# Expert-routed gated projection and quantised gated feed-forward over sorted tokens

A Trainium2 kernel in raw Bass, and a series of changes to it. Each change is traced through the code, then its result is given.

TensorE one-hot matmuls sort the tokens by expert, and GpSimd gathers their rows into `xs` by indirect DMA. A walk over `STEPS` pairs of tile and expert follows: rows are normalised, split into high and low halves, multiplied by the expert matrix in `M` (`product_z`), gated (`product_h`), transposed (`turn_h`), multiplied back (`product_y`) and added to `xs` (`add_expert`). During the walk the first `EARLY` weight slabs in `W8` are rounded; a second phase runs the gate, up and down products and scatters the rows. Eight PSUM banks are shared by hand, so `Z[0]`, `Z[1]` and `HT` reuse banks that held `MT_FIRST` during setup. Each engine runs its own program, and named semaphores with explicit counts are all that orders one engine against another.

## The inputs

The reference program's inputs, by name, type and shape:

~~~text
x: float32 [4, 512, 512]
itok_BxS_13_99985: int32 [4, 512]
ctx_2048: float32 [4, 512, 512]
g_xattn: float32 [1]
g_ffn: float32 [1]
L0_ffn_gate_w: float32 [512, 1536]
L0_ffn_up_w: float32 [512, 1536]
L0_ffn_down_w: float32 [1536, 512]
L0_ffn_gate_scale: float32 [1536]
L0_ffn_up_scale: float32 [1536]
L0_ffn_down_scale: float32 [512]
~~~

## The kernel

This version passes the check below. Parts that the changes do not touch are left out, as marked.

~~~python
from contextlib import ExitStack
import concourse.bass as bass
from concourse import mybir
F32, F16, BF16, I32 = mybir.dt.float32, mybir.dt.float16, mybir.dt.bfloat16, mybir.dt.int32
ALU = mybir.AluOpType
ACT = mybir.ActivationFunctionType
AX = mybir.AxisListType
RMAX = bass.bass_isa.ReduceOp.max
ds = bass.ds
P = 128
LN_EPS = 1e-5
VOCAB, EXPERTS = 25000, 4
PER_EXPERT = VOCAB // EXPERTS
X_SCALE = 2.0 ** 11
POW2_MASK = 0x7F800000
FP8_STEP = 2.0 ** 20
FP8_FLOOR = FP8_STEP * 2.0 ** -6 * (1 + 2.0 ** -19)
def build(nc, x, token_ids, ctx, g_xattn, g_ffn, gate_w, up_w, down_w, gate_scale, up_scale, down_scale, out):
    B, S, D = x.shape
    TOK = B * S
    TILES = TOK // P
    E = ctx.shape[0]
    KC = D // P
    INNER = gate_w.shape[1]
    IC = INNER // P
    STEPS = TILES + E - 1
    GROUPS = TOK // 512
    TPG = TILES // GROUPS
    SLABS = 3 * IC
    EARLY = 21
    EARLY_NORMS = 18
    LATE_ORDER = ("g2", "d3", "g3", "d4", "g4", "g5", "d5", "g6", "g7", "d6", "d7", "d8", "d9", "d10", "d11")
    TURNS = {25: 11, 27: 12, 29: 13, 31: 14, 33: 15}
# ... lines 34 to 37 left out
    ROUNDS = TILES + STATS1_LEAD + STATS2_LAG
    PER_WORD = 8
    WORDS = -(-STEPS // PER_WORD)
# ... lines 41 to 48 left out
    with ExitStack() as stack:
        def sb(name, shape, dt):
            return stack.enter_context(nc.sbuf_tensor(name, shape, dt))
        def sem(name):
            return stack.enter_context(nc.semaphore(name))
        xs = sb("xs", [P, TILES, D], F32)
        M = sb("M", [P, E, 2, KC, 512], F16)
# ... lines 56 to 160 left out
        f_scale = sb("f_scale", [P, IC], F32)
        f_inv = sb("f_inv", [P, IC], F32)
        gate_mul = sb("gate_mul", [P, IC], F32)
        up_mul0 = sb("up_mul0", [P, IC], F32)
        up_mul = sb("up_mul", [P, IC], F32)
        bank = [stack.enter_context(nc.psum_tensor(f"bank{i}", [P, 512], F32)) for i in range(8)]
        Z = [bank[0], bank[5]]
        XT = [bank[2], bank[4]]
        HT, Y, M0_SUM, SMALL = bank[1], bank[3], bank[4], bank[6]
        MT_FIRST = [bank[5], bank[7], bank[0], bank[1]]
        ACC = [bank[0], bank[1], bank[2], bank[3]]
        GATE = [bank[5], bank[7]]
        UP = [bank[6], bank[4]]
        M_SUM = 192
        consts = sem("consts")
        ids_in = sem("ids_in")
        params_in = sem("params_in")
        dsc_in = sem("dsc_in")
        ctx_in = [sem(f"ctx_in{e}") for e in range(E)]
        w_in = [sem(f"w_in{i}") for i in range(4)]
        sort_v = sem("sort_v")
        onehot_done = sem("onehot_done")
        counts_done = sem("counts_done")
        rank_read = sem("rank_read")
# ... lines 185 to 193 left out
        walk_done = sem("walk_done")
        scales_done = sem("scales_done")
        tanh_done = sem("tanh_done")
        gates_done = sem("gates_done")
        dsb_done = sem("dsb_done")
        ssq_done = sem("ssq_done")
        msum_done = sem("msum_done")
        mchain = sem("mchain")
        mscale_done = sem("mscale_done")
        mT_done = sem("mT_done")
        mhi_done = sem("mhi_done")
        stats_done = sem("stats_done")
        aggregated = sem("aggregated")
        mv_done = sem("mv_done")
        ln_chain = sem("ln_chain")
        ln_done = sem("ln_done")
        ys_done = sem("ys_done")
        step_hot_done = sem("step_hot_done")
        step_sel_done = sem("step_sel_done")
# ... lines 213 to 272 left out
        N_CONSTS = 17
        def expert_rows(e):
            if e < 2:
                return cs[:, e]
            return X2[:, KC * e:KC * e + KC].rearrange("p t a k i -> p t (a k i)").bitcast(F32)
        def expert_split(e):
            first = 12 + 2 * KC * (e - 1)
            return W8[:, first:first + 2 * KC, :].rearrange("p n i -> p (n i)").bitcast(F16).rearrange(
                "p (r a i) -> p r a i", r=KC, a=2)
        def slab_tile(g, t):
            v = X2[:, g * TPG + t] if isinstance(g, int) else X2[:, ds(g * TPG + t, 1)]
            pat = "p a k i -> p (a k i)" if isinstance(g, int) else "p t a k i -> p (t a k i)"
            return v.rearrange(pat).bitcast(F32)
        def x2_part(tile, part):
            return X2[:, tile, part]
        def x2_row(tile, part):
            return x2rows[:, tile % 2, part * D:(part + 1) * D]
        def x2_landed(engine, tile):
            for slot in range(2):
                engine.wait_ge(x2T_in[slot], 16 * ((tile - slot) // 2 + 1))
        def x_tile(tile, part, k):
            if isinstance(tile, int):
                return X2[:, tile, part, k, :]
            return X2[:, ds(tile, 1), part, k, :].rearrange("p t i -> p (t i)")
        def x2_group(g, part, k):
            if isinstance(g, int):
                return X2[:, g * TPG:(g + 1) * TPG, part, k, :]
            return X2[:, ds(g * TPG, TPG), part, k, :]
        def slab_slot(n):
            return n % 4
        def slab_turn(n):
            return sum(slab_slot(m) == slab_slot(n) for m in range(n + 1))
        def slab_before(n):
            return max((m for m in range(n) if slab_slot(m) == slab_slot(n)), default=None)
        def gu_slab(a, k):
            n = 2 * KC * a + k
            return n if n < EARLY_NORMS else EARLY + LATE_ORDER.index(f"g{k}")
        def down_slab(c):
            return EARLY_NORMS + c if EARLY_NORMS + c < EARLY else EARLY + LATE_ORDER.index(f"d{c}")
        def walk_words(engine):
            engine.wait_ge(walk_done, 1)
            return [None] * WORDS
        def load_word(engine, words, i):
            words[i] = engine.value_load(walk[0:1, i:i + 1], min_val=0, max_val=4 ** PER_WORD - 1)
        def expert_of(words, s):
            return (words[s // PER_WORD] >> (2 * (s % PER_WORD))) & 3
        def quantised(lo):
            return 0 if lo < 2 or lo >= STEPS - 1 else 2 if lo in (7, 9, 12, 14, 16) else 1
        def first_slab(lo):
            return sum(quantised(i) for i in range(lo))
        def slot_of(n, lo, i):
            return slab_slot(n) if isinstance(n, int) else (first_slab(lo) + i) % 2
        def slabs_of(s, lo):
            return [s - lo + first_slab(lo) + i for i in range(quantised(lo))]
        def squared_of(s, lo):
            return [s - lo + first_slab(lo - 2) + i for i in range(quantised(lo - 2))] if lo < STEPS - 1 else []
        def is_last_unit(g, c):
            return isinstance(g, int) and g == GROUPS - 1 and c == IC - 1
        def half_tokens(i):
            return slice(i * 2 * P, (i + 1) * 2 * P)
        def fuse_part(g, c, part):
            return last_parts[:, part, :] if is_last_unit(g, c) else (fh, fl)[part][:, c % 2, :]
        def xs_tile(tile):
            if isinstance(tile, int):
                return xs[:, tile, :]
            return xs[:, ds(tile, 1), :].rearrange("p a d -> p (a d)")
        def ln_col(r, which, i):
            if isinstance(r, int):
                return ln_tab[:, r, which, i:i + 1]
            return ln_tab[:, ds(r, 1), which, i:i + 1].rearrange("p a i -> p (a i)")
# ... lines 343 to 376 left out
            def turn_x2(tile):
                sp.wait_ge(x2lo_done, tile + 1)
                sp.dma_start_transpose(X2[:, tile].rearrange("p a k i -> p (a k) i"),
                                       x2rows[:, tile % 2, :]).then_inc(x2T_in[tile % 2], 16)
# ... lines 381 to 396 left out
        def _(pool):
# ... lines 398 to 422 left out
            def last_hot(c):
                return g.tensor_scalar(row_hot[:, c, :], iota_q[:], row_f[:, c:c + 1], None, ALU.is_equal)
# ... lines 425 to 432 left out
            def gather(t, done):
                g.indirect_dma_start(out=xs[:, t, :], out_offset=None, in_=x_rows[:],
                                     in_offset=bass.IndirectOffsetOnAxis(ap=order[:, t:t + 1], axis=0)
                                     ).then_inc(done, 16)
# ... lines 437 to 464 left out
            def y_table(i, experts, steps):
# ... lines 466 to 486 left out
                pool.wait_ge(y_all_done, 1 + i)
                g.tensor_tensor(y_step[:, steps], mask[:, steps], y_all[:, steps], ALU.mult).then_inc(y_table_done, 1)
            def expert_low(e):
                pool.wait_ge(m_scaled, e - 1)
                for r in range(KC):
                    g.tensor_tensor(expert_split(e)[:, r, 1, :], expert_rows(e)[:, r, :], expert_split(e)[:, r, 0, :],
                                    ALU.subtract).then_inc(mlow_pool, 1)
            gather(0, gathered[0])
            gather(1, gathered[1])
# ... lines 496 to 509 left out
            def round_slab(n, slot):
# ... lines 511 to 515 left out
                dst = W8[:, n, :] if isinstance(n, int) else W8[:, ds(n, 1), :].rearrange("p a n -> p (a n)")
                g.tensor_tensor(dst, w_sum[:], w_big[:, slot], ALU.subtract).then_inc(q_done, 1)
            def ffn_norm(i, lo, hi):
                pool.wait_ge(b2_done, i + 1)
# ... lines 520 to 523 left out
            def x2_low(tile):
                pool.wait_ge(x2n_done, tile + 1)
                g.tensor_tensor(x2_row(tile, 1), x2n[:, tile % 2, :], x2_row(tile, 0),
                                ALU.subtract).then_inc(x2lo_done, 1)
            def step(s, lo):
                if lo >= X2_LAG:
                    x2_low(s - X2_LAG)
                if lo == 2:
                    round_slab(0, 0)
                ln_scalars(s + STATS1_LEAD, lo % 2, 0 if lo + STATS1_LEAD < TILES else 1,
                           2 if lo >= STATS2_LAG else 1)
                if lo == 0:
                    gather(8, gathered[5])
                    gather(9, gathered[5])
                    expert_low(2)
                if lo == 1:
                    y_table(1, E, slice(E - 1, STEPS))
                slabs = slabs_of(s, lo) if lo != 2 else []
                for i, n in enumerate(slabs):
                    if n == 12:
                        pool.wait_ge(m_ready, E)
                    round_slab(n, slot_of(n, lo, i))
                if 2 <= lo < 5:
                    for t in range(6 + 2 * lo, 8 + 2 * lo):
                        gather(t, gathered[6 if lo == 2 else 7])
                if lo == STEPS - 2:
                    ffn_norm(0, 0, 2 * KC)
# ... lines 551 to 558 left out
            for t in range(TILES):
# ... lines 560 to 566 left out
                g.indirect_dma_start(out=out_rows[:], out_offset=bass.IndirectOffsetOnAxis(
                    ap=order[:, t:t + 1], axis=0), in_=xs[:, t, :], in_offset=None).then_inc(stored, 16)
            pool.wait_ge(stored, 16 * TILES)
        @block.scalar
        def _(act):
            a = nc.scalar
            def squares(e, lo, hi, col, before):
                if lo == 0:
                    act.wait_ge(ctx_in[e], 16)
                if before:
                    act.wait_ge(ssq_done, before)
                first = SLABS - KC
                a.activation(W8[:, first + lo:first + hi, :].rearrange("p n i -> p (n i)"),
                             expert_rows(e)[:, lo:hi].rearrange("p r d -> p (r d)"), ACT.Square,
                             accum_out=part_ssq[:, col:col + 1]).then_inc(ssq_done, 1)
            def first_high():
                act.wait_ge(mscale_done, 1)
                for k in range(KC):
                    act.wait_ge(mT_done, k + 1)
                    a.activation(M[:, 0, 0, k, :], MT_FIRST[k][:], ACT.Identity,
                                 scale=m_scale[:, 0:1]).then_inc(mhi_done, 1)
            def expert_rows_high(e):
                act.wait_ge(mscale_done, 2 if e < E - 1 else 3)
                a.activation(expert_split(e)[:, :, 0, :], expert_rows(e), ACT.Copy,
                             scale=m_scale[:, e:e + 1]).then_inc(m_split, 1)
            def expert_rows_scaled(e):
                act.wait_ge(m_split, e)
                a.activation(expert_rows(e), expert_rows(e), ACT.Copy,
                             scale=m_scale[:, e:e + 1]).then_inc(m_scaled, 1)
            def normalise(tile):
                act.wait_ge(ln_done, tile + 1)
                if tile:
                    act.wait_ge(xT_done, tile)
                a.activation(xn[:], xs[:, tile, :], ACT.Identity, scale=ln_tab[:, tile, 0, 0:1],
                             bias=ln_tab[:, tile, 0, 1:2]).then_inc(xn_done, 1)
            def x_high(tile):
                act.wait_ge(xT_done, tile + 1)
                a.activation(x2_part(tile, 0), XT[tile % 2][:].rearrange("p (k i) -> p k i", k=KC),
                             ACT.Copy).then_inc(xhi_done, 1)
# ... lines 606 to 625 left out
            def scale_down(c):
                act.wait_ge(fscale_done, 1 + c // (2 * KC))
                act.wait_ge(q_done, down_slab(c) + 1)
                w = W8[:, down_slab(c), :]
                a.activation(w, w, ACT.Copy, scale=f_inv[:, c:c + 1]).then_inc(scaled, 1)
            act.wait_ge(consts, 1)
            a.activation(warm[:], zero[:, 0:1], ACT.Silu)
            squares(0, 0, KC, 0, 0)
            squares(1, 0, KC, 1, 1)
            first_high()
            squares(2, 0, KC // 2, 2, 2)
            normalise(0)
            act.wait_ge(params_in, 64)
            a.activation(tgx[:], gx[:], ACT.Tanh).then_inc(tanh_done, 1)
            a.activation(tgf[:], gf[:], ACT.Tanh).then_inc(tanh_done, 1)
            x_high(0)
            squares(2, KC // 2, KC, E, 3)
            normalise(1)
            def silu(s, lo):
                act.wait_ge(z_done, s + 1)
                if lo == 0:
# ... lines 647 to 657 left out
            def step(s, lo):
                if lo < 2 or lo in (3, 4):
                    x_high(s + 1)
                if lo < 2:
                    normalise(s + 2)
                if lo == 2:
                    expert_rows_high(2)
                    normalise(4)
                    expert_rows_scaled(2)
                    h_high(1, 1)
                if lo == 3:
                    expert_rows_high(3)
                silu(s, lo)
                if lo == 1:
                    x_high(3)
                if 5 <= lo < TILES - 1:
                    x_high(s + 1)
                if lo in (1, 3):
                    h_high(s - 1, lo - 1)
                if 3 <= lo < TILES - 2:
                    normalise(s + 2)
                if lo >= 4:
                    h_high(s - 1, lo - 1)
                if lo == 0:
                    expert_rows_high(1)
                if lo == 1:
                    squares(3, 0, KC, 3, 4)
                for n in slabs_of(s, lo):
                    slab_abs(n, slab_slot(n), slab_turn(n), slab_before(n))
                for n in squared_of(s, lo):
                    slab_square(n, n % 2, n)
                if lo >= NORM2_LAG:
                    normalise2(s - NORM2_LAG)
# ... lines 691 to 717 left out
            def late_abs(c):
                for n in range(EARLY + 2 * c, min(EARLY + 2 * c + 2, SLABS)):
                    slab_abs(n, slab_slot(n), slab_turn(n), slab_before(n))
# ... lines 721 to 766 left out
        def _(dve):
            v = nc.vector
            chained = [0]
            def link(ins, s_, count):
                count[0] += 1
                ins.then_inc(s_, 1)
                dve.wait_ge(s_, count[0])
            mcount = [0]
            def expert_scales(lo, hi):
                c = slice(lo, hi)
                dve.wait_ge(msum_done, 1 if lo == 0 else 2 if lo == 1 else 3)
                src = M0_SUM[:, 0:1] if lo == 0 else SMALL[:, M_SUM + lo:M_SUM + hi]
                link(v.tensor_scalar(m_sum[:, c], src, 2.0 ** -40, 2.0 ** 80,
                                     ALU.max, ALU.min), mchain, mcount)
                link(v.tensor_scalar(half_exp[:, c], m_sum[:, c].bitcast(I32), 24, None,
                                     ALU.arith_shift_right), mchain, mcount)
                link(v.tensor_scalar(m_exp[:, c], half_exp[:, c], -1.0, float(127 + 77), ALU.mult, ALU.add),
                     mchain, mcount)
                link(v.tensor_scalar(m_scale[:, c].bitcast(I32), m_exp[:, c], 23, None,
                                     ALU.logical_shift_left), mchain, mcount)
                link(v.reciprocal(m_inv[:, c], m_scale[:, c]), mchain, mcount)
                v.tensor_scalar(z_scale[:, c], m_inv[:, c], 1.0 / X_SCALE, None, ALU.mult)
                v.tensor_scalar(h_scale[:, c], m_scale[:, c], 2.0 ** -24 / X_SCALE, None, ALU.mult)
                v.tensor_tensor(m_inv2[:, c], m_inv[:, c], m_inv[:, c], ALU.mult).then_inc(mscale_done, 1)
            def expert_y_scales(i, lo, hi):
                c = slice(lo, hi)
                if i == 0:
                    dve.wait_ge(tanh_done, 2)
                    v.tensor_scalar(tgx24[:], tgx[:], 2.0 ** 24, None, ALU.mult).then_inc(gates_done, 1)
                    dve.wait_ge(gates_done, 1)
                dve.wait_ge(mscale_done, 2 + i)
                v.scalar_tensor_tensor(out=y_scale[:, c], in0=m_inv2[:, c], scalar=tgx24[:, 0:1], in1=m_inv[:, c],
                                       op0=ALU.mult, op1=ALU.mult).then_inc(ys_done, 1)
            def prepare(slot, lo, hi):
                v.scalar_tensor_tensor(out=prep[:, slot, lo:hi, 0], in0=mv[:, slot, lo:hi, 0], scalar=-1.0,
                                       in1=ln_mul[:, lo:hi, 0], op0=ALU.mult, op1=ALU.mult)
                v.scalar_tensor_tensor(out=prep[:, slot, lo:hi, 1], in0=mv[:, slot, lo:hi, 1], scalar=LN_EPS,
                                       in1=ln_mul[:, lo:hi, 1], op0=ALU.add, op1=ALU.mult).then_inc(mv_done, 1)
            dve.wait_ge(ids_in, 16)
            dve.wait_ge(consts, N_CONSTS)
            for j in range(1, E):
                ins = v.tensor_scalar(cge[:, j], ids[:], float((E - j) * PER_EXPERT), None, ALU.is_ge)
            link(ins, sort_v, chained)
            v.tensor_tensor(onehot[:], cge[:, 1:E + 1, :].rearrange("p e c -> p (e c)"),
                            cge[:, 0:E, :].rearrange("p e c -> p (e c)"), ALU.subtract).then_inc(onehot_done, 1)
            dve.wait_ge(counts_done, 1)
            total = SMALL[:, 64:128]
            link(v.tensor_tensor_scan(incl[:], ones64[:], total, 0.0, ALU.mult, ALU.add), sort_v, chained)
            link(v.tensor_tensor(base[:], incl[:], total, ALU.subtract), sort_v, chained)
            v.tensor_tensor(rank_e[:], SMALL[:, 0:64], base[:], ALU.add).then_inc(rank_read, 1)
            dve.wait_ge(rank_read, 1)
            link(v.tensor_tensor(rank_m[:], rank_e[:], onehot[:], ALU.mult), sort_v, chained)
# ... lines 819 to 826 left out
            v.tensor_tensor(tile_eq[:], iota_q[:, 0:TILES].unsqueeze(1).to_broadcast([P, TILES, TILES]),
                            tile_f[:].unsqueeze(2).to_broadcast([P, TILES, TILES]),
                            ALU.is_equal).then_inc(tile_eq_done, 1)
            for c in range(TILES - 3):
                ins = v.tensor_scalar(row_hot[:, c, :], iota_q[:], row_f[:, c:c + 1], None, ALU.is_equal)
                if c in (TILES // 2 - 1, TILES - 4):
                    ins.then_inc(row_hot_done, 1)
            def copy_order():
                dve.wait_ge(order_mm, 1)
                v.tensor_copy(order[:], SMALL[:, 128:128 + TILES]).then_inc(order_done, 1)
            copy_order()
            expert_scales(0, 1)
            def first_low(chunks):
                for k in chunks:
                    dve.wait_ge(mhi_done, k + 1)
                    ins = v.scalar_tensor_tensor(out=M[:, 0, 1, k, :], in0=MT_FIRST[k][:], scalar=m_scale[:, 0:1],
                                                 in1=M[:, 0, 0, k, :], op0=ALU.mult, op1=ALU.subtract)
                    if k == KC - 1:
                        ins.then_inc(m_ready, 1)
            dve.wait_ge(mscale_done, 1)
            def step_no(ins):
                ins.then_inc(sort_v, 1)
                chained[0] += 1
# ... lines 850 to 860 left out
            dve.wait_ge(sort_v, chained[0])
            dve.nop(nofuse=True).then_inc(e_of_done, 1)
            step_no(v.scalar_tensor_tensor(out=e_pairs[:], in0=e_of[:, 1::2], scalar=4.0, in1=e_of[:, 0::2],
                                           op0=ALU.mult, op1=ALU.add))
            dve.wait_ge(gathered[0], 16)
            v.bn_stats(stats[:, 0, 0, :], xs[:, 0, :]).then_inc(stats_done, 1)
            dve.wait_ge(sort_v, chained[0])
            step_no(v.scalar_tensor_tensor(out=e_quads[:], in0=e_pairs[:, 1::2], scalar=16.0, in1=e_pairs[:, 0::2],
                                           op0=ALU.mult, op1=ALU.add))
            dve.wait_ge(stats_done, 1)
            v.bn_aggr(mv[:, 0, 0, :], stats[:, 0, 0, :]).then_inc(aggregated, 1)
            dve.wait_ge(sort_v, chained[0])
            v.tensor_copy(e_words[:, 2:3], e_quads[:, 4:5])
            step_no(v.scalar_tensor_tensor(out=e_words[:, 0:2], in0=e_quads[:, 1:4:2], scalar=256.0,
                                           in1=e_quads[:, 0:3:2], op0=ALU.mult, op1=ALU.add))
            dve.wait_ge(aggregated, 1)
            prepare(0, 0, 1)
            dve.wait_ge(sort_v, chained[0])
            v.tensor_copy(walk[:], e_words[:]).then_inc(walk_done, 1)
            first_low(range(1, KC))
            def slab_big(n, slot):
                dve.wait_ge(abs_done, n + 1)
                v.tensor_scalar(w_big[:, slot], w_big[:, slot], FP8_FLOOR, None, ALU.max).then_inc(big_done, 1)
            def tile_stats(slot, which, tile):
                return v.bn_stats(stats[:, slot, which, :], xs_tile(tile))
            def aggregate(r, slot, lo, hi):
                dve.wait_ge(stats_done, r + 1)
                if not (isinstance(r, int) and r < STATS1_LEAD):
                    dve.wait_ge(ln_done, r - 1)
                dve.nop(nofuse=True)
                for i in range(lo, hi):
                    ins = v.bn_aggr(mv[:, slot, i, :], stats[:, slot, i, :])
                ins.then_inc(aggregated, 1)
                dve.wait_ge(aggregated, r + 1)
                dve.nop(nofuse=True)
                prepare(slot, lo, hi)
            def h_low(s, lo):
                dve.wait_ge(hhi_done, s + 1)
                v.tensor_tensor(hTl[:, lo % 2, :], HT[:], hTh[:, lo % 2, :], ALU.subtract).then_inc(hlo_done, 1)
            def x1_low(tile):
                dve.wait_ge(xhi_done, tile + 1)
                v.tensor_tensor(x2_part(tile, 1), XT[tile % 2][:].rearrange("p (k i) -> p k i", k=KC), x2_part(tile, 0),
                                ALU.subtract).then_inc(xlo_done, 1)
            dve.wait_ge(gathered[1], 32)
            tile_stats(1, 0, 1).then_inc(stats_done, 1)
            aggregate(1, 1, 0, 1)
            x1_low(0)
            def zh_tables(i, experts, steps):
                n = steps.stop - steps.start
                dve.wait_ge(mscale_done, 2 + i)
                dve.wait_ge(step_hot_done, 1)
                for part, scales in enumerate((z_scale, h_scale)):
                    ins = v.tensor_tensor(step_sel[:, part, 0:experts, steps], step_hot[:, 0:experts, steps],
                                          scales[:, 0:experts].unsqueeze(2).to_broadcast([P, experts, n]), ALU.mult)
                ins.then_inc(step_sel_done, 1)
                dve.wait_ge(step_sel_done, 1 + i)
                for part, table in enumerate((z_step, h_step)):
                    ins = v.tensor_reduce(table[:, steps], step_sel[:, part, 0:experts, steps].rearrange("p e s -> p s e"),
                                          AX.X, ALU.add)
                ins.then_inc(zh_tables_done, 1)
            def add_expert(s):
                dve.wait_ge(y_table_done, 1 if s < E - 1 else 2)
                dve.wait_ge(y_done, s + 1)
                dve.wait_ge(xn_done, min(s + 2, TILES))
                row = xs_tile((s - expert_of(words, s)) & (TILES - 1) if s else 0)
                v.scalar_tensor_tensor(out=row, in0=Y[:], scalar=y_step[:, s:s + 1], in1=row,
                                       op0=ALU.mult, op1=ALU.add).then_inc(x1_done, 1)
            fcount = [0]
            def norm_sums(norms, a0, a1):
                for a in range(a0, a1):
                    src = norms[:, (a - a0) * 2 * KC * KC:(a - a0 + 1) * 2 * KC * KC]
# ... lines 932 to 939 left out
            def ffn_norms(a0, a1):
                dve.wait_ge(norms_read, 1 + a0 // 2)
                c = slice(a0 * KC, a1 * KC)
                v.tensor_tensor(nn[:, c], col_ssq[:, 0, c], col_ssq[:, 1, c], ALU.mult)
                link(v.tensor_tensor(gu[:, c], gs[:, c], us[:, c], ALU.mult), fchain, fcount)
                link(v.tensor_tensor(gu2[:, c], gu[:, c], gu[:, c], ALU.mult), fchain, fcount)
                link(v.tensor_tensor(b2[:, c], nn[:, c], gu2[:, c], ALU.mult), fchain, fcount)
                v.tensor_scalar(b2c[:, c], b2[:, c], 1e-30, 1e38, ALU.max, ALU.min).then_inc(b2_done, 1)
# ... lines 948 to 955 left out
            def round_stats(s, lo):
                if lo < 8 and lo % 2 == 0:
                    dve.wait_ge(gathered[3 + lo // 2], 32)
                if lo == 8:
                    dve.wait_ge(gathered[7], 64)
                first, last = (0 if lo + STATS1_LEAD < TILES else 1), (2 if lo >= STATS2_LAG else 1)
                slot = lo % 2
                if first == 0:
                    ins = tile_stats(slot, 0, s + STATS1_LEAD)
                if last == 2:
                    dve.wait_ge(x1_done, s - 2)
                    ins = tile_stats(slot, 1, s - STATS2_LAG)
                ins.then_inc(stats_done, 1)
                aggregate(s + STATS1_LEAD, slot, first, last)
            def expert_low(e):
                dve.wait_ge(m_split, e)
                for r in range(0, KC, 2):
                    v.scalar_tensor_tensor(out=expert_split(e)[:, r:r + 2, 1, :], in0=expert_rows(e)[:, r:r + 2, :],
                                           scalar=m_scale[:, e:e + 1], in1=expert_split(e)[:, r:r + 2, 0, :],
                                           op0=ALU.mult, op1=ALU.subtract).then_inc(mlow_done, 2)
            def product_h(s, lo):
                dve.wait_ge(silu_done, s + 1)
                if lo == 0:
                    scale = h_scale[:, 0:1]
                else:
                    dve.wait_ge(zh_tables_done, 1 if lo < E - 1 else 2)
                    dve.wait_ge(hT_done, s)
                    scale = h_step[:, s:s + 1]
                v.scalar_tensor_tensor(out=h[:], in0=Z[lo % 2][:], scalar=scale, in1=silu_z[:],
                                       op0=ALU.mult, op1=ALU.mult).then_inc(h_done, 1)
            def hot_steps():
                v.tensor_tensor(step_hot[:], e_of[:, 0:STEPS].unsqueeze(1).to_broadcast([P, E, STEPS]),
                                iota_q[:, 0:E].unsqueeze(2).to_broadcast([P, E, STEPS]),
                                ALU.is_equal).then_inc(step_hot_done, 1)
            tile_stats(2, 0, 2).then_inc(stats_done, 1)
            aggregate(2, 2, 0, 1)
            words = walk_words(dve)
            load_word(v, words, 0)
            def step(s, lo):
                if lo < 2 or lo in (3, 4):
                    x1_low(s + 1)
                if lo == 4:
                    round_stats(3, 3)
                if lo == 0:
                    expert_scales(1, E - 1)
                    dve.wait_ge(gathered[2], 16)
                    tile_stats(3, 0, 3).then_inc(stats_done, 1)
                    aggregate(3, 3, 0, 1)
                if lo == 1:
                    expert_low(1)
                    h_low(0, 0)
                    round_stats(0, 0)
                    x1_low(3)
                if lo == 2:
                    round_stats(1, 1)
                    expert_scales(E - 1, E)
                    expert_y_scales(1, E - 1, E)
                    add_expert(0)
                if lo == 3:
                    expert_low(3)
                    h_low(s - 1, lo - 1)
                    add_expert(1)
                product_h(s, lo)
                if lo == 0:
                    hot_steps()
                    zh_tables(0, E - 1, slice(0, E - 1))
                    expert_y_scales(0, 0, E - 1)
                if 5 <= lo < TILES - 1:
                    x1_low(s + 1)
                if lo >= 2 and lo != 3:
                    h_low(s - 1, lo - 1)
                if lo == STEPS - 1:
                    norms_in()
                    add_expert(s - 2)
                    ffn_norms(0, 2)
                if lo == 2:
                    zh_tables(1, E, slice(E - 1, STEPS))
                    v.tensor_copy(gs[:], SMALL[:, 160:160 + IC])
                    v.tensor_copy(us[:], SMALL[:, 176:176 + IC]).then_inc(scales_done, 1)
                if lo in (5, 6):
                    load_word(v, words, lo - 4)
                if lo == 3:
                    round_stats(2, 2)
                if lo == 4:
                    add_expert(2)
                if lo >= 4:
                    round_stats(s, lo)
                for n in slabs_of(s, lo):
                    slab_big(n, slab_slot(n))
                if 5 <= lo < STEPS - 1:
                    add_expert(s - 2)
                if lo == 6:
                    dve.wait_ge(scales_done, 1)
                    v.tensor_scalar(gate_mul[:], gs[:], 1.0 / X_SCALE, None, ALU.mult)
                    v.tensor_scalar(up_mul0[:], us[:], 1.0 / X_SCALE, None, ALU.mult).then_inc(gates_done, 1)
            for s in range(STEPS):
                step(s, s)
# ... lines 1053 to 1063 left out
            def late_round(n):
                if n < SLABS:
                    dve.wait_ge(sum_done, n + 1)
                    v.scalar_tensor_tensor(out=W8[:, n, :], in0=w_big[:, slab_slot(n)], scalar=FP8_FLOOR, in1=w_sum[:],
                                           op0=ALU.max, op1=ALU.subtract, reverse1=True).then_inc(q_done, 1)
            def unit_fuse(g, c):
                u = g * IC + c
# ... lines 1071 to 1087 left out
            def half_unit_low(i):
                c = IC - 1
                dve.wait_ge(half_fh, i + 1)
                v.tensor_tensor(last_parts[:, 1, half_tokens(i)], fuse[:, c % 2, half_tokens(i)],
                                last_parts[:, 0, half_tokens(i)], ALU.subtract).then_inc(half_fl, 1)
            def unit_low(g, c):
                u = g * IC + c
# ... lines 1095 to 1097 left out
                v.tensor_tensor(fuse_part(g, c, 1), fuse[:, c % 2, :], fuse_part(g, c, 0),
                                ALU.subtract).then_inc(fl_done, 1)
            h_low(STEPS - 1, STEPS - 1)
            ffn_scales(0, 0, 2)
# ... lines 1102 to 1113 left out
            def group(g, first, last):
                for c in range(2, IC - 1 if last else IC):
# ... lines 1116 to 1130 left out
                    if first and c == IC - 2:
                        dve.wait_ge(dsc_in, 16)
                        dve.wait_ge(tanh_done, 2)
                        v.tensor_scalar(dsb[:], dsc[:], tgf[:, 0:1], None, ALU.mult).then_inc(dsb_done, 1)
                if last:
                    for i in range(2):
# ... lines 1137 to 1161 left out
        def _(pe):
            t_ = nc.tensor
            def transpose4(dst, src, done):
                for k in range(KC):
                    ins = t_.matmul(dst[:, k * P:(k + 1) * P], src[:, k * P:(k + 1) * P], ident[:],
                                    is_transpose=True, start=(k == 0), stop=(k == KC - 1))
                ins.then_inc(done, 1)
            pe.wait_ge(consts, N_CONSTS)
            pe.wait_ge(onehot_done, 1)
            t_.matmul(SMALL[:, 0:64], below[:], onehot[:], start=True, stop=True)
            t_.matmul(SMALL[:, 64:128], ones[:], onehot[:], start=True, stop=True).then_inc(counts_done, 1)
            def first_turn(chunks):
                pe.wait_ge(ctx_in[0], 16)
# ... lines 1175 to 1188 left out
                                start=(c == 0), stop=(c == TILES - 1))
            ins.then_inc(order_mm, 1)
            pe.wait_ge(ssq_done, 1)
            t_.matmul(M0_SUM[:, 0:1], ones32[:], part_ssq[:, 0:1], start=True, stop=True).then_inc(msum_done, 1)
            first_turn(range(KC // 2, KC))
            for i in range(16):
                t_.matmul(XT[0][:], row_hot[:, 0, :], row_hot[:, 0:KC, :].rearrange("p c i -> p (c i)"),
                          start=True, stop=True)
            pe.wait_ge(order_done, 1)
            pe.wait_ge(xn_done, 1)
            transpose4(XT[0], xn, xT_done)
            def expert_block(e, part, k):
                if isinstance(e, int):
                    return M[:, e, part, k, :]
                return M[:, ds(e, 1), part, k, :].rearrange("p a f -> p (a f)")
            words = walk_words(pe)
            def z_operands(s, lo):
                e = expert_of(words, s) if lo else 0
                tile = (s - e) & (TILES - 1)
                return e + 1, [(x_tile(tile, lhs, k), expert_block(e, rhs, k))
                        for lhs, rights in ((0, (0, 1)), (1, (0,))) for k in range(KC) for rhs in rights]
            def turn_x(tile):
                if tile >= 2:
                    pe.wait_ge(xlo_done, tile - 1)
                pe.wait_ge(xn_done, tile + 1)
                transpose4(XT[tile % 2], xn, xT_done)
            def product_z(s, lo, matrices, operands):
                pe.wait_ge(m_ready, matrices)
                pe.wait_ge(xhi_done, min(s + 1, TILES))
                if lo >= 2:
                    pe.wait_ge(h_done, s - 1)
                for n, (lhs, rhs) in enumerate(operands):
                    if n == 2 * KC:
                        pe.wait_ge(xlo_done, min(s + 1, TILES))
                    if lo == 0 and n == 2 * KC:
                        turn_x(1)
                        pe.wait_ge(ssq_done, 4)
                        t_.matmul(SMALL[:, M_SUM + 1:M_SUM + E - 1], ones32[:], part_ssq[:, 1:E - 1], start=True,
                                  stop=False)
                        t_.matmul(SMALL[:, M_SUM + E - 2:M_SUM + E - 1], ones32[:], part_ssq[:, E:E + 1], start=False,
                                  stop=True).then_inc(msum_done, 1)
                    ins = t_.matmul(Z[lo % 2][:], lhs, rhs, start=(n == 0), stop=(n == 3 * KC - 1))
                ins.then_inc(z_done, 1)
            def turn_h(s, lo):
                pe.wait_ge(h_done, s + 1)
                if lo >= 1:
                    pe.wait_ge(hlo_done, s)
                transpose4(HT, h, hT_done)
            def product_y(s, lo):
                e = expert_of(words, s) if lo else 0
                pe.wait_ge(hhi_done, s + 1)
                if lo >= 1:
                    pe.wait_ge(x1_done, s)
                for k in range(KC):
                    for part in range(2):
                        t_.matmul(Y[:], hTh[:, lo % 2, k * P:(k + 1) * P], expert_block(e, part, k),
                                  start=(k == 0 and part == 0), stop=False)
                pe.wait_ge(hlo_done, s + 1)
                for k in range(KC):
                    ins = t_.matmul(Y[:], hTl[:, lo % 2, k * P:(k + 1) * P], expert_block(e, 0, k), start=False,
                                    stop=(k == KC - 1))
                ins.then_inc(y_done, 1)
            def step(s, lo):
                if 1 <= lo < E:
                    turn_x(s + 1)
                product_z(s, lo, *z_next[0])
                if E <= lo < TILES - 1:
                    turn_x(s + 1)
                if lo in (2, 3):
                    product_y(s - 2, lo - 2)
                if lo >= 1:
                    turn_h(s - 1, lo - 1)
                if lo == 2:
                    pe.wait_ge(params_in, 64)
                    pe.wait_ge(mscale_done, 2)
                    t_.matmul(SMALL[:, 160:160 + IC], gs_rows[:], ident[0:IC, 0:IC], is_transpose=True, start=True,
                              stop=True)
                    t_.matmul(SMALL[:, 176:176 + IC], us_rows[:], ident[0:IC, 0:IC], is_transpose=True, start=True,
                              stop=True)
                for n in squared_of(s - 1, lo - 1) if lo >= 1 else ():
                    norms(n, n, n % 2, SMALL, KC * n)
                if lo < STEPS - 1:
                    z_next[0] = z_operands(s + 1, lo + 1)
                if lo == 2:
                    pe.wait_ge(ssq_done, E + 1)
                    t_.matmul(SMALL[:, M_SUM + E - 1:M_SUM + E], ones32[:], part_ssq[:, E - 1:E], start=True,
                              stop=True).then_inc(msum_done, 1)
                if lo >= 4:
                    product_y(s - 2, lo - 2)
            def norms(n, count, slot, dst, col):
                pe.wait_ge(sq_done, count + 1)
                if isinstance(n, int) and n == 0:
                    pe.wait_ge(scales_done, 1)
                for j in range(KC):
                    out_col = dst[:, col + j:col + j + 1] if isinstance(col, int) else dst[:, ds(col + j, 1)]
                    ins = t_.matmul(out_col, sq[:, slot, j * P:(j + 1) * P], ones[:, 0:1], start=True, stop=True)
                ins.then_inc(norm_done, 1)
            for i in range(WORDS):
                load_word(t_, words, i)
            z_next = [z_operands(0, 0)]
            for s in range(STEPS):
                step(s, s)
            def late_norms_of(c):
                pe.wait_ge(sg_done, c)
                for i in range(2):
                    norms(gu_slab(2, 2 + 2 * (c - 5) + i), EARLY_NORMS + 2 * (c - 5) + i, i, GATE[(c + 1) % 2], i * KC)
            def gate_or_up(g, c, which):
                a, j = c // KC, c % KC
# ... lines 1297 to 1381 left out
_INS = ["x", "itok_BxS_13_99985", "ctx_2048", "g_xattn", "g_ffn", "L0_ffn_gate_w", "L0_ffn_up_w", "L0_ffn_down_w",
        "L0_ffn_gate_scale", "L0_ffn_up_scale", "L0_ffn_down_scale"]
def kernel(**inputs):
# ... lines 1385 to 1389 left out
    for name in _INS:
        a = np.ascontiguousarray(inputs[name])
        arrays["in_" + name] = a
        args.append(nc.dram_tensor("in_" + name, a.shape, mybir.dt.from_np(a.dtype), kind="ExternalInput").ap())
    args.append(nc.dram_tensor("out_0", inputs["x"].shape, mybir.dt.float32, kind="ExternalOutput").ap())
# ... lines 1395 to 1398 left out
~~~

## The check

Each version is built for the chip and then run in the instruction-level simulator with its race detector on. The run must end, and the outputs must be finite and agree with the reference within bounds. A version can fail by a data race (a PSUM bank conflict among them), a semaphore race, a deadlock, NaN or inf, wrong values, a read of memory that it has not written, or a refusal by the build. The simulator fills memory that was never written with NaN and refuses most reads of bytes that still belong to an earlier tile.

## Change 1, to the kernel above

This one passes the check and is taken as given; some later changes start from it.

~~~diff
--- before.py
+++ after.py
@@ -172,6 +172,7 @@
         GATE = [bank[5], bank[7]]
         UP = [bank[6], bank[4]]
         M_SUM = 192
+        HOT = bank[7][:, 0:E * STEPS].rearrange("p (e s) -> p e s", e=E)
         consts = sem("consts")
         ids_in = sem("ids_in")
         params_in = sem("params_in")
@@ -200,6 +201,7 @@
         msum_done = sem("msum_done")
         mchain = sem("mchain")
         mscale_done = sem("mscale_done")
+        minv2_done = sem("minv2_done")
         mT_done = sem("mT_done")
         mhi_done = sem("mhi_done")
         stats_done = sem("stats_done")
@@ -634,7 +636,6 @@
             squares(1, 0, KC, 1, 1)
             first_high()
             squares(2, 0, KC // 2, 2, 2)
-            normalise(0)
             act.wait_ge(params_in, 64)
             a.activation(tgx[:], gx[:], ACT.Tanh).then_inc(tanh_done, 1)
             a.activation(tgf[:], gf[:], ACT.Tanh).then_inc(tanh_done, 1)
@@ -877,7 +878,11 @@
             prepare(0, 0, 1)
             dve.wait_ge(sort_v, chained[0])
             v.tensor_copy(walk[:], e_words[:]).then_inc(walk_done, 1)
-            first_low(range(1, KC))
+            first_low([1])
+            dve.wait_ge(ln_chain, 1)
+            v.tensor_scalar(xn[:], xs[:, 0, :], mv[:, 0, 0, 0:1], ln_tab[:, 0, 0, 0:1], ALU.subtract,
+                            ALU.mult).then_inc(xn_done, 1)
+            first_low(range(2, KC))
             def slab_big(n, slot):
                 dve.wait_ge(abs_done, n + 1)
                 v.tensor_scalar(w_big[:, slot], w_big[:, slot], FP8_FLOOR, None, ALU.max).then_inc(big_done, 1)
@@ -908,9 +913,9 @@
             def zh_tables(i, experts, steps):
                 n = steps.stop - steps.start
                 dve.wait_ge(mscale_done, 2 + i)
-                dve.wait_ge(step_hot_done, 1)
+                dve.wait_ge(step_hot_done, 2)
                 for part, scales in enumerate((z_scale, h_scale)):
-                    ins = v.tensor_tensor(step_sel[:, part, 0:experts, steps], step_hot[:, 0:experts, steps],
+                    ins = v.tensor_tensor(step_sel[:, part, 0:experts, steps], HOT[:, 0:experts, steps],
                                           scales[:, 0:experts].unsqueeze(2).to_broadcast([P, experts, n]), ALU.mult)
                 ins.then_inc(step_sel_done, 1)
                 dve.wait_ge(step_sel_done, 1 + i)
@@ -987,6 +992,9 @@
                 v.tensor_tensor(step_hot[:], e_of[:, 0:STEPS].unsqueeze(1).to_broadcast([P, E, STEPS]),
                                 iota_q[:, 0:E].unsqueeze(2).to_broadcast([P, E, STEPS]),
                                 ALU.is_equal).then_inc(step_hot_done, 1)
+                v.tensor_tensor(HOT, e_of[:, 0:STEPS].unsqueeze(1).to_broadcast([P, E, STEPS]),
+                                iota_q[:, 0:E].unsqueeze(2).to_broadcast([P, E, STEPS]),
+                                ALU.is_equal).then_inc(step_hot_done, 1)
             tile_stats(2, 0, 2).then_inc(stats_done, 1)
             aggregate(2, 2, 0, 1)
             words = walk_words(dve)
@@ -1008,9 +1016,9 @@
                     x1_low(3)
                 if lo == 2:
                     round_stats(1, 1)
+                    add_expert(0)
                     expert_scales(E - 1, E)
-                    expert_y_scales(1, E - 1, E)
-                    add_expert(0)
+                    zh_tables(1, E, slice(E - 1, STEPS))
                 if lo == 3:
                     expert_low(3)
                     h_low(s - 1, lo - 1)
@@ -1029,7 +1037,7 @@
                     add_expert(s - 2)
                     ffn_norms(0, 2)
                 if lo == 2:
-                    zh_tables(1, E, slice(E - 1, STEPS))
+                    expert_y_scales(1, E - 1, E)
                     v.tensor_copy(gs[:], SMALL[:, 160:160 + IC])
                     v.tensor_copy(us[:], SMALL[:, 176:176 + IC]).then_inc(scales_done, 1)
                 if lo in (5, 6):
@@ -1195,13 +1203,14 @@
                 t_.matmul(XT[0][:], row_hot[:, 0, :], row_hot[:, 0:KC, :].rearrange("p c i -> p (c i)"),
                           start=True, stop=True)
             pe.wait_ge(order_done, 1)
+            words = walk_words(pe)
+            load_word(t_, words, 0)
             pe.wait_ge(xn_done, 1)
             transpose4(XT[0], xn, xT_done)
             def expert_block(e, part, k):
                 if isinstance(e, int):
                     return M[:, e, part, k, :]
                 return M[:, ds(e, 1), part, k, :].rearrange("p a f -> p (a f)")
-            words = walk_words(pe)
             def z_operands(s, lo):
                 e = expert_of(words, s) if lo else 0
                 tile = (s - e) & (TILES - 1)
@@ -1254,10 +1263,6 @@
                 product_z(s, lo, *z_next[0])
                 if E <= lo < TILES - 1:
                     turn_x(s + 1)
-                if lo in (2, 3):
-                    product_y(s - 2, lo - 2)
-                if lo >= 1:
-                    turn_h(s - 1, lo - 1)
                 if lo == 2:
                     pe.wait_ge(params_in, 64)
                     pe.wait_ge(mscale_done, 2)
@@ -1265,14 +1270,20 @@
                               stop=True)
                     t_.matmul(SMALL[:, 176:176 + IC], us_rows[:], ident[0:IC, 0:IC], is_transpose=True, start=True,
                               stop=True)
-                for n in squared_of(s - 1, lo - 1) if lo >= 1 else ():
-                    norms(n, n, n % 2, SMALL, KC * n)
-                if lo < STEPS - 1:
-                    z_next[0] = z_operands(s + 1, lo + 1)
                 if lo == 2:
                     pe.wait_ge(ssq_done, E + 1)
                     t_.matmul(SMALL[:, M_SUM + E - 1:M_SUM + E], ones32[:], part_ssq[:, E - 1:E], start=True,
                               stop=True).then_inc(msum_done, 1)
+                if lo in (2, 3):
+                    product_y(s - 2, lo - 2)
+                if lo >= 1:
+                    turn_h(s - 1, lo - 1)
+                for n in squared_of(s - 1, lo - 1) if lo >= 1 else ():
+                    norms(n, n, n % 2, SMALL, KC * n)
+                if lo in (3, 4):
+                    load_word(t_, words, lo - 2)
+                if lo < STEPS - 1:
+                    z_next[0] = z_operands(s + 1, lo + 1)
                 if lo >= 4:
                     product_y(s - 2, lo - 2)
             def norms(n, count, slot, dst, col):
@@ -1283,8 +1294,6 @@
                     out_col = dst[:, col + j:col + j + 1] if isinstance(col, int) else dst[:, ds(col + j, 1)]
                     ins = t_.matmul(out_col, sq[:, slot, j * P:(j + 1) * P], ones[:, 0:1], start=True, stop=True)
                 ins.then_inc(norm_done, 1)
-            for i in range(WORDS):
-                load_word(t_, words, i)
             z_next = [z_operands(0, 0)]
             for s in range(STEPS):
                 step(s, s)
~~~

## Change 2, on top of change 1

~~~diff
--- before.py
+++ after.py
@@ -167,7 +167,7 @@
         Z = [bank[0], bank[5]]
         XT = [bank[2], bank[4]]
         HT, Y, M0_SUM, SMALL = bank[1], bank[3], bank[4], bank[6]
-        MT_FIRST = [bank[5], bank[7], bank[0], bank[1]]
+        MT_FIRST = [bank[0], bank[7], bank[5], bank[1]]
         ACC = [bank[0], bank[1], bank[2], bank[3]]
         GATE = [bank[5], bank[7]]
         UP = [bank[6], bank[4]]
@@ -787,8 +787,8 @@
                                      ALU.logical_shift_left), mchain, mcount)
                 link(v.reciprocal(m_inv[:, c], m_scale[:, c]), mchain, mcount)
                 v.tensor_scalar(z_scale[:, c], m_inv[:, c], 1.0 / X_SCALE, None, ALU.mult)
-                v.tensor_scalar(h_scale[:, c], m_scale[:, c], 2.0 ** -24 / X_SCALE, None, ALU.mult)
-                v.tensor_tensor(m_inv2[:, c], m_inv[:, c], m_inv[:, c], ALU.mult).then_inc(mscale_done, 1)
+                v.tensor_scalar(h_scale[:, c], m_scale[:, c], 2.0 ** -24 / X_SCALE, None,
+                                ALU.mult).then_inc(mscale_done, 1)
             def expert_y_scales(i, lo, hi):
                 c = slice(lo, hi)
                 if i == 0:
@@ -796,6 +796,8 @@
                     v.tensor_scalar(tgx24[:], tgx[:], 2.0 ** 24, None, ALU.mult).then_inc(gates_done, 1)
                     dve.wait_ge(gates_done, 1)
                 dve.wait_ge(mscale_done, 2 + i)
+                v.tensor_tensor(m_inv2[:, c], m_inv[:, c], m_inv[:, c], ALU.mult).then_inc(minv2_done, 1)
+                dve.wait_ge(minv2_done, 1 + i)
                 v.scalar_tensor_tensor(out=y_scale[:, c], in0=m_inv2[:, c], scalar=tgx24[:, 0:1], in1=m_inv[:, c],
                                        op0=ALU.mult, op1=ALU.mult).then_inc(ys_done, 1)
             def prepare(slot, lo, hi):
@@ -1227,6 +1229,8 @@
                 if lo >= 2:
                     pe.wait_ge(h_done, s - 1)
                 for n, (lhs, rhs) in enumerate(operands):
+                    if lo == 0 and n == KC:
+                        pe.wait_ge(m_ready, 1)
                     if n == 2 * KC:
                         pe.wait_ge(xlo_done, min(s + 1, TILES))
                     if lo == 0 and n == 2 * KC:
~~~

The change swaps two banks in `MT_FIRST`, signals `mscale_done` from the `h_scale` write, computes `m_inv2` inside `expert_y_scales`, and adds an `m_ready` wait in `product_z`. Two things are to be checked: whether every read of `MT_FIRST[0]` in `bank[0]` precedes the first matmul into `Z[0]`, and whether `m_inv2` is complete for each expert slice before `y_scale` reads it.

For step 0 `z_operands` returns `e + 1`, which is 1, and `pe.wait_ge(m_ready, matrices)` stands ahead of the loop whose `n == 0` matmul opens `Z[0]`. `m_ready` first rises in `first_low` when `k == KC - 1`, chunk 3, and that chunk waits for `mhi_done` at 4, so all four ScalarE reads in `first_high` are over. The Trainium skill (PSUM — Partial Sum Buffer) states that VectorE's queue is strictly first in, first out; chunk 0 is taken there ahead of `first_low([1])`, so its read of `bank[0]` ends before chunk 3 signals. The wait at `n == KC` repeats a count already held.

`expert_scales` runs on slices 0:1, 1:3 and 3:4, raises `mscale_done` to 1, 2 and 3, and closes `m_inv` through `link` before that. `expert_y_scales(0, 0, E - 1)` waits for 2, writes `m_inv2[:, 0:3]` and waits for `minv2_done` at 1. `expert_y_scales(1, E - 1, E)` waits for 3, writes column 3 and waits for 2. Each `y_scale` reads exactly the slice just completed.

Verdict: it passes the check.

Result: the version passed the check.

## Change 3, on top of change 2

~~~diff
--- before.py
+++ after.py
@@ -884,7 +884,6 @@
             dve.wait_ge(ln_chain, 1)
             v.tensor_scalar(xn[:], xs[:, 0, :], mv[:, 0, 0, 0:1], ln_tab[:, 0, 0, 0:1], ALU.subtract,
                             ALU.mult).then_inc(xn_done, 1)
-            first_low(range(2, KC))
             def slab_big(n, slot):
                 dve.wait_ge(abs_done, n + 1)
                 v.tensor_scalar(w_big[:, slot], w_big[:, slot], FP8_FLOOR, None, ALU.max).then_inc(big_done, 1)
@@ -911,6 +910,7 @@
             dve.wait_ge(gathered[1], 32)
             tile_stats(1, 0, 1).then_inc(stats_done, 1)
             aggregate(1, 1, 0, 1)
+            first_low(range(2, KC))
             x1_low(0)
             def zh_tables(i, experts, steps):
                 n = steps.stop - steps.start
@@ -1217,14 +1217,18 @@
                 e = expert_of(words, s) if lo else 0
                 tile = (s - e) & (TILES - 1)
                 return e + 1, [(x_tile(tile, lhs, k), expert_block(e, rhs, k))
-                        for lhs, rights in ((0, (0, 1)), (1, (0,))) for k in range(KC) for rhs in rights]
+                        for lhs, rights in (((0, (0, 1)), (1, (0,))) if lo else ((0, (0,)), (0, (1,)), (1, (0,))))
+                        for k in range(KC) for rhs in rights]
             def turn_x(tile):
                 if tile >= 2:
                     pe.wait_ge(xlo_done, tile - 1)
                 pe.wait_ge(xn_done, tile + 1)
                 transpose4(XT[tile % 2], xn, xT_done)
             def product_z(s, lo, matrices, operands):
-                pe.wait_ge(m_ready, matrices)
+                if lo:
+                    pe.wait_ge(m_ready, matrices)
+                else:
+                    pe.wait_ge(mhi_done, KC)
                 pe.wait_ge(xhi_done, min(s + 1, TILES))
                 if lo >= 2:
                     pe.wait_ge(h_done, s - 1)
@@ -1233,13 +1237,6 @@
                         pe.wait_ge(m_ready, 1)
                     if n == 2 * KC:
                         pe.wait_ge(xlo_done, min(s + 1, TILES))
-                    if lo == 0 and n == 2 * KC:
-                        turn_x(1)
-                        pe.wait_ge(ssq_done, 4)
-                        t_.matmul(SMALL[:, M_SUM + 1:M_SUM + E - 1], ones32[:], part_ssq[:, 1:E - 1], start=True,
-                                  stop=False)
-                        t_.matmul(SMALL[:, M_SUM + E - 2:M_SUM + E - 1], ones32[:], part_ssq[:, E:E + 1], start=False,
-                                  stop=True).then_inc(msum_done, 1)
                     ins = t_.matmul(Z[lo % 2][:], lhs, rhs, start=(n == 0), stop=(n == 3 * KC - 1))
                 ins.then_inc(z_done, 1)
             def turn_h(s, lo):
@@ -1265,6 +1262,13 @@
                 if 1 <= lo < E:
                     turn_x(s + 1)
                 product_z(s, lo, *z_next[0])
+                if lo == 0:
+                    turn_x(1)
+                    pe.wait_ge(ssq_done, 4)
+                    t_.matmul(SMALL[:, M_SUM + 1:M_SUM + E - 1], ones32[:], part_ssq[:, 1:E - 1], start=True,
+                              stop=False)
+                    t_.matmul(SMALL[:, M_SUM + E - 2:M_SUM + E - 1], ones32[:], part_ssq[:, E:E + 1], start=False,
+                              stop=True).then_inc(msum_done, 1)
                 if E <= lo < TILES - 1:
                     turn_x(s + 1)
                 if lo == 2:
~~~

The change delays `first_low(range(2, KC))` past tile 1's statistics, starts tile 0's `product_z` on `mhi_done` with regrouped operands, and moves `turn_x(1)` and the `msum_done` matmuls behind it. Two things are to be checked: whether `first_low`'s read of `MT_FIRST[0]` precedes the first write of `Z[0]`, and whether the `m_ready` wait at `n == KC` precedes every operand using `M[:, 0, 1]`.

`MT_FIRST[0]` is `bank[0]`, which is also `Z[0]`. ScalarE reads it in `first_high`, and TensorE waits for `mhi_done` at `KC`, which is 4, before `n == 0`. VectorE takes chunk 0 ahead of `first_low([1])`, and its `xn` write follows in the same first-in, first-out queue; TensorE has passed `pe.wait_ge(xn_done, 1)` before its first transpose of `xn`. Both readers are finished when `Z[0]` opens. The delayed chunks 2 and 3 lie in `bank[5]` and `bank[1]`; `bank[5]` is `Z[1]` and `bank[1]` is `HT`, both first written in step 1, behind step 0's `m_ready` wait.

For `lo == 0` the operands run in three passes of four: `n` 0 to 3 pair the high halves, 4 to 7 use `M[:, 0, 1]`, 8 to 11 use the low half of x. The `m_ready` wait at `n == 4` precedes the second pass and `xlo_done` at `n == 8` the third. The delayed `first_low` sits behind the `gathered[1]` wait and `aggregate(1, 1, 0, 1)`, which waits on VectorE's own counts, so nothing there needs `turn_x(1)`. VectorE asks for `msum_done` at 2 only in its step 0, after `x1_low(0)`.

Verdict: it passes the check.

Result: the version passed the check.

## Change 4, to the kernel above

~~~diff
--- before.py
+++ after.py
@@ -1218,6 +1218,8 @@
                 if lo >= 2:
                     pe.wait_ge(h_done, s - 1)
                 for n, (lhs, rhs) in enumerate(operands):
+                    if lo == 0 and n == KC:
+                        pe.wait_ge(m_ready, 1)
                     if n == 2 * KC:
                         pe.wait_ge(xlo_done, min(s + 1, TILES))
                     if lo == 0 and n == 2 * KC:
@@ -1254,10 +1256,6 @@
                 product_z(s, lo, *z_next[0])
                 if E <= lo < TILES - 1:
                     turn_x(s + 1)
-                if lo in (2, 3):
-                    product_y(s - 2, lo - 2)
-                if lo >= 1:
-                    turn_h(s - 1, lo - 1)
                 if lo == 2:
                     pe.wait_ge(params_in, 64)
                     pe.wait_ge(mscale_done, 2)
~~~

The change adds an `m_ready` wait at `n == KC` in tile 0's `product_z` and removes from TensorE's `step` the `product_y` calls for steps 2 and 3 and the `turn_h` call. Two things are to be checked: whether `hT_done` still reaches the counts that `product_h` and the `h_high` path need, and whether `y_done` still reaches the counts that `add_expert` waits for.

`turn_h` ends in `transpose4(HT, h, hT_done)`, one count per call, and TensorE's `step` made that call under `if lo >= 1`. With the lines gone, its steps leave `hT_done` at 0. ScalarE's step 1 calls `h_high(0, 0)`, the path that takes its values from `HT` and needs the first count, ahead of `squares(3, 0, KC, 3, 4)`. VectorE's step 1 stops in `h_low(0, 0)` on `hhi_done` at 1; the `product_h` behind it wants `hT_done` at 1 itself.

TensorE runs on into step 2, where `h_done` at 1 is met from VectorE's step 0, and stops at `pe.wait_ge(ssq_done, E + 1)`, a count of 5. Four `squares` calls precede ScalarE's steps; the fifth is the one behind `h_high(0, 0)`. ScalarE waits for a transpose of `h`, and TensorE cannot go on to issue one until ScalarE moves.

`y_done` is a second fault: `product_y(0)` and `product_y(1)` are gone, and `add_expert(0)` wants 1 in VectorE's step 2. VectorE never leaves step 1, so the circle comes first.

Verdict: it deadlocks.

Result: the version deadlocked.

~~~text
DeadlockException: Deadlock detected!
simulate(): machine quiescent with 14 timeline(s) still parked — deadlock:
  Core 0: ACT waits for PE, PE waits for ACT.
  The program has branches, so an instruction said to be still to come may never run.
  Core 0: ACT is stuck at I-702 (Activation, kernel.py:657): hT_done (Sem171) is 0 and must be >= 1. PE I-5667 (Matmult, kernel.py:1166) would add 1, but comes 843 instructions after I-3293, where PE is stuck.
  Core 0: PE is stuck at I-3293 (Matmult, kernel.py:1272): ssq_done (Sem137) is 4 and must be >= 5. ACT I-705 (Activation, kernel.py:579) would add 1, but comes 2 instructions after I-702, where ACT is stuck.
[cut]
~~~

## Change 5, on top of change 1

~~~diff
--- before.py
+++ after.py
@@ -167,7 +167,7 @@
         Z = [bank[0], bank[5]]
         XT = [bank[2], bank[4]]
         HT, Y, M0_SUM, SMALL = bank[1], bank[3], bank[4], bank[6]
-        MT_FIRST = [bank[5], bank[7], bank[0], bank[1]]
+        MT_FIRST = [bank[0], bank[7], bank[5], bank[1]]
         ACC = [bank[0], bank[1], bank[2], bank[3]]
         GATE = [bank[5], bank[7]]
         UP = [bank[6], bank[4]]
@@ -1215,18 +1215,24 @@
                 e = expert_of(words, s) if lo else 0
                 tile = (s - e) & (TILES - 1)
                 return e + 1, [(x_tile(tile, lhs, k), expert_block(e, rhs, k))
-                        for lhs, rights in ((0, (0, 1)), (1, (0,))) for k in range(KC) for rhs in rights]
+                        for lhs, rights in (((0, (0, 1)), (1, (0,))) if lo else ((0, (0,)), (0, (1,)), (1, (0,))))
+                        for k in range(KC) for rhs in rights]
             def turn_x(tile):
                 if tile >= 2:
                     pe.wait_ge(xlo_done, tile - 1)
                 pe.wait_ge(xn_done, tile + 1)
                 transpose4(XT[tile % 2], xn, xT_done)
             def product_z(s, lo, matrices, operands):
-                pe.wait_ge(m_ready, matrices)
+                if lo:
+                    pe.wait_ge(m_ready, matrices)
+                else:
+                    pe.wait_ge(mhi_done, KC)
                 pe.wait_ge(xhi_done, min(s + 1, TILES))
                 if lo >= 2:
                     pe.wait_ge(h_done, s - 1)
                 for n, (lhs, rhs) in enumerate(operands):
+                    if lo == 0 and n == KC:
+                        pe.wait_ge(m_ready, 1)
                     if n == 2 * KC:
                         pe.wait_ge(xlo_done, min(s + 1, TILES))
                     if lo == 0 and n == 2 * KC:
~~~

The change swaps two banks in `MT_FIRST`, groups tile 0's `product_z` operands into three passes, and starts that product on `mhi_done` with an `m_ready` wait at `n == KC`. Two things are to be checked: whether both engines' reads of `MT_FIRST[0]` in `bank[0]` precede the first matmul into `Z[0]`, and whether no operand before `n == KC` uses the low half `M[:, 0, 1]`.

`MT_FIRST[0]` is now `bank[0]`, the bank of `Z[0]`. ScalarE's `first_high` adds one to `mhi_done` per chunk read, and `product_z` in step 0 waits for `KC`, all four, before `n == 0`. VectorE takes chunk 0 ahead of `first_low([1])`; the `xn` write comes after both in its first-in, first-out queue and raises `xn_done`. TensorE passed `pe.wait_ge(xn_done, 1)` before `transpose4(XT[0], xn, xT_done)`, which precedes the product. Both reads are therefore over when `Z[0]` is opened. The chunks read after `xn` lie in `bank[5]` and `bank[1]`; `bank[5]` is `Z[1]` and `bank[1]` is `HT`, both first written in step 1, behind the `m_ready` wait.

For `lo == 0` the list walks `(0, (0,))`, then `(0, (1,))`, then `(1, (0,))`, each over `k` from 0 to 3. Indices 0 to 3 use `M[:, 0, 0]`, which `mhi_done` at 4 covers; `M[:, 0, 1]` first appears at `n == 4`, exactly where `pe.wait_ge(m_ready, 1)` stands. The low half of x starts at `n == 8`, which is `2 * KC`, so the `xlo_done` wait still fits.

Verdict: it passes the check.

Result: the version passed the check.

## Change 6, on top of change 5

~~~diff
--- before.py
+++ after.py
@@ -167,7 +167,7 @@
         Z = [bank[0], bank[5]]
         XT = [bank[2], bank[4]]
         HT, Y, M0_SUM, SMALL = bank[1], bank[3], bank[4], bank[6]
-        MT_FIRST = [bank[0], bank[7], bank[5], bank[1]]
+        MT_FIRST = [bank[5], bank[7], bank[0], bank[1]]
         ACC = [bank[0], bank[1], bank[2], bank[3]]
         GATE = [bank[5], bank[7]]
         UP = [bank[6], bank[4]]
@@ -787,8 +787,8 @@
                                      ALU.logical_shift_left), mchain, mcount)
                 link(v.reciprocal(m_inv[:, c], m_scale[:, c]), mchain, mcount)
                 v.tensor_scalar(z_scale[:, c], m_inv[:, c], 1.0 / X_SCALE, None, ALU.mult)
-                v.tensor_scalar(h_scale[:, c], m_scale[:, c], 2.0 ** -24 / X_SCALE, None, ALU.mult)
-                v.tensor_tensor(m_inv2[:, c], m_inv[:, c], m_inv[:, c], ALU.mult).then_inc(mscale_done, 1)
+                v.tensor_scalar(h_scale[:, c], m_scale[:, c], 2.0 ** -24 / X_SCALE, None,
+                                ALU.mult).then_inc(mscale_done, 1)
             def expert_y_scales(i, lo, hi):
                 c = slice(lo, hi)
                 if i == 0:
@@ -796,6 +796,8 @@
                     v.tensor_scalar(tgx24[:], tgx[:], 2.0 ** 24, None, ALU.mult).then_inc(gates_done, 1)
                     dve.wait_ge(gates_done, 1)
                 dve.wait_ge(mscale_done, 2 + i)
+                v.tensor_tensor(m_inv2[:, c], m_inv[:, c], m_inv[:, c], ALU.mult).then_inc(minv2_done, 1)
+                dve.wait_ge(minv2_done, 1 + i)
                 v.scalar_tensor_tensor(out=y_scale[:, c], in0=m_inv2[:, c], scalar=tgx24[:, 0:1], in1=m_inv[:, c],
                                        op0=ALU.mult, op1=ALU.mult).then_inc(ys_done, 1)
             def prepare(slot, lo, hi):
~~~

The change restores the earlier `MT_FIRST` order, signals `mscale_done` from the `h_scale` write, and computes `m_inv2` in `expert_y_scales` behind `minv2_done`. Two things are to be checked: whether `m_inv2` is complete for each slice before `y_scale` reads it, and whether `first_low`'s read of `MT_FIRST[2]` in `bank[0]` is ordered before `product_z`'s first matmul into `Z[0]`.

`expert_y_scales` waits for `mscale_done` at 2, writes `m_inv2[:, 0:3]`, raises `minv2_done` to 1 and waits for it; its second call does the same for column 3 with counts 3 and 2. `m_inv` was closed by `link` before `h_scale` signalled. `y_scale` reads a finished slice both times.

`MT_FIRST[2]` is now `bank[0]`. VectorE's order is `first_low([1])`, the `xn` write that raises `xn_done`, then `k == 2` reading `bank[0]`, then `k == 3` raising `m_ready`. Before its `n == 0` matmul into `Z[0]`, also `bank[0]`, TensorE waits for `xn_done` at 1, `mhi_done` at 4 and `xhi_done` at 1. The first reaches VectorE only up to the `xn` write; the other two come from ScalarE, and the chunk 2 read itself merely waits for `mhi_done` at 3. The `m_ready` wait stands at `n == KC`, four matmuls too late.

So nothing orders that read against the write, on all 128 partitions. The Trainium skill (PSUM — Partial Sum Buffer) states that two engines on one bank and quadrant at once raise a collision error and can spoil the read. This is a data race.

Verdict: it fails with a data race.

Result: the version failed with a data race.

~~~text
PsumBankConflict: PSUM bank conflict (core 0): PE WRITE(bank0) and the earlier DVE READ(bank0) both use PSUM bank 0, partitions 0-31, and nothing orders them: the earlier instruction is DVE instruction #55 and engine PE is only synchronized with DVE instructions through #54. Two engines may not access one 2048-byte PSUM bank within the same 32-partition quadrant at the same time, reads included and whether or not their bytes overlap (here partitions 0-127 on DVE and 0-127 on PE): the bank is one single-ported RAM per partition and the hardware does not arbitrate. On trn2 the NEFF runs to completion and NRT reports TRAINIUM_NC_ERROR_TYPE_PSUM_COLLISION (NRT_EXEC_COMPLETED_WITH_ERR, code 1004), a colliding read can return corrupted data and a colliding Activation or DVE write is mostly dropped; measured for every pairing of a PE write, an Activation read or write and a DVE read or write in one block, clean across quadrants and across banks. Order the two with a semaphore wait, or put them on different banks. (neuron-cc's scheduler fences such pairs, in a pass concourse does not run; Tile serializes the accesses to each PSUM bank.)
[cut]
~~~

## Change 7, on top of change 2

~~~diff
--- before.py
+++ after.py
@@ -167,7 +167,7 @@
         Z = [bank[0], bank[5]]
         XT = [bank[2], bank[4]]
         HT, Y, M0_SUM, SMALL = bank[1], bank[3], bank[4], bank[6]
-        MT_FIRST = [bank[0], bank[7], bank[5], bank[1]]
+        MT_FIRST = [bank[5], bank[7], bank[0], bank[1]]
         ACC = [bank[0], bank[1], bank[2], bank[3]]
         GATE = [bank[5], bank[7]]
         UP = [bank[6], bank[4]]
@@ -1229,8 +1229,6 @@
                 if lo >= 2:
                     pe.wait_ge(h_done, s - 1)
                 for n, (lhs, rhs) in enumerate(operands):
-                    if lo == 0 and n == KC:
-                        pe.wait_ge(m_ready, 1)
                     if n == 2 * KC:
                         pe.wait_ge(xlo_done, min(s + 1, TILES))
                     if lo == 0 and n == 2 * KC:
~~~

The change restores the earlier `MT_FIRST` bank order and removes the `m_ready` wait at `n == KC` inside tile 0's `product_z`. Two things are to be checked: whether the wait on `m_ready` at the head of `product_z` covers every use of `M[:, 0, 1]`, and whether all reads of `MT_FIRST[2]`, now in `bank[0]`, precede the first matmul into `Z[0]`.

For `lo == 0` the operand list alternates high and low per chunk, so `M[:, 0, 1]` is used from `n == 1` on. `pe.wait_ge(m_ready, matrices)` stands at the head of `product_z`, outside the loop, with `matrices` equal to 1. `m_ready` first rises on the `k == KC - 1` write in `first_low`, the last of the four low chunks in VectorE's first-in, first-out queue. One count there covers all four chunks, and the removed wait asked for the same 1 on a counter that only rises.

`MT_FIRST[2]` has two readers. ScalarE's `first_high` adds the third `mhi_done` count after it, and `first_low` at `k == 3` waits for the fourth. VectorE's read is the `k == 2` pass of `first_low(range(2, KC))`. That pass follows the `xn` write, so `xn_done` says nothing of it, but it precedes the `k == 3` pass that raises `m_ready`. TensorE holds that count before the `n == 0` matmul into `Z[0]`, so `bank[0]` is free. `bank[5]`, now `MT_FIRST[0]`, is `Z[1]`, first written in step 1, behind the same wait.

Verdict: it passes the check.

Result: the version passed the check.
